# A change to a kernel

A Trainium2 kernel in raw Bass. Each change is traced through the code before it is run; then its result is given, and at the end why.

## The inputs

From the reference program:

~~~python
kernel_name = 'mk_xattn_ffn_d1_seqx_r8_fab4b9'
~~~

The reference program's inputs, by name, type and shape:

~~~text
x: float32 [32, 64, 512]
ctx_4096: float32 [32, 64, 512]
L0_ffn_gate_w: float32 [16, 512]
L0_ffn_w_gate_up: float32 [16, 256, 512]
L0_ffn_w_down: float32 [16, 512, 128]
L0_ffn_shared_w_gate_up: float32 [1024, 512]
L0_ffn_shared_w_down: float32 [512, 512]
~~~

## The kernel

This version passes the check below. Parts that the changes do not touch are left out, as marked.

~~~python
from contextlib import ExitStack
import numpy as np
import concourse.bass as bass
from concourse import mybir
F32 = mybir.dt.float32
F32R = mybir.dt.float32r
I32 = mybir.dt.int32
U32 = mybir.dt.uint32
ALU = mybir.AluOpType
ACT = mybir.ActivationFunctionType
AX = mybir.AxisListType
P = 128
SEQS, L, D = 32, 64, 512
TOKENS = SEQS * L
PAIRS = TOKENS // P
KB = D // P
TOPK = 8
SEGS = 2 * KB
E = 16
INTER = 128
SHARED = 512
SB = SHARED // P
CHOICES = 2
SLOT_TILES = (CHOICES * TOKENS + E * (P - 1)) // P
JW = SLOT_TILES + 1
RING = 4
EXPERT = KB * 2 * INTER + D
DOWN = KB * 2 * INTER
SLOT = 2 * EXPERT
ROWS_LOW, ROWS_HIGH = 4, 8
ROWS = ROWS_LOW + ROWS_HIGH
XG = 6
GROUPS = 4
GT = PAIRS // GROUPS
EPS = 1e-5
EVEN = 96
HALF = 64
TAKEN = -3.0e38
YTILES = 10
YBUFS = YTILES * CHOICES
SPLIT_FIRST = 2
def angles(odd):
    t, r = np.arange(L)[:, None], np.arange(32)[None, :]
    return t, np.pi * (2 * r + odd) * t / L
# ... lines 45 to 58 left out
def inverse(odd, sign, scale):
    t, angle = angles(odd)
    re, im = 2 * np.cos(angle).T / L, 2 * np.sin(angle).T / L
    out = np.stack([re - sign * im, sign * im, -re])
    if not odd:
        out[0, 0], out[1, 0], out[2, 0] = 1 / L, (-1.0) ** t[:, 0] / L, 0.0
    return out * scale
def mixed(context):
    (e0, e1, e2), (o0, o1, o2) = forward(0, context), forward(1, context)
    first, rest = np.concatenate([e0, e1, e2, o0], axis=1), np.zeros((P, P))
    for s in range(2):
        rest[s * L:(s + 1) * L, s * L:(s + 1) * L] = np.concatenate([o1, o2], axis=1)
    return np.concatenate([first, first]), rest
def unmixed():
    (e0, e1, e2), (o0, o1, o2) = inverse(0, -1, 0.5), inverse(1, -1, 0.5)
    rest = np.zeros((P, P))
    for s in range(2):
        rest[s * L:(s + 1) * L, s * L:(s + 1) * L] = np.concatenate([o1, o2])
    return np.concatenate([e0, e1, e2, o0]), rest
CONSTANTS = [
# ... lines 79 to 84 left out
EARLY = 3 + 4 * P
def constants():
    p = np.arange(P)
    values = {
# ... lines 89 to 92 left out
        "count": np.tile(p, (P, 1)), "tile_edge": np.tile(np.where(np.arange(E) > 0, P * np.arange(E), -1), (P, 1)),
# ... lines 94 to 97 left out
def build(nc, x, ctx, consts, gate, w_experts, sh_gu, sh_down, out):
    with ExitStack() as stack:
        def sb(name, shape, dt=F32):
            return stack.enter_context(nc.sbuf_tensor(name, shape, dt))
        def over(tenants):
            held = ExitStack()
            made = [held.enter_context(nc.sbuf_tensor(n, [P, w], dt)) for n, w, dt in tenants]
            held.close()
            return made
        sems = {}
        def sem(name):
            sems[name] = stack.enter_context(nc.semaphore(name))
            return sems[name]
        def wait(eng, s, value):
            if not (isinstance(value, int) and value <= 0):
                eng.wait_ge(s, value)
        def apart(eng, passed):
            eng.sem_inc(passed, 1)
        x2_rows = nc.dram_tensor("x2_rows", [TOKENS, D], F32, kind="Internal").ap()
        x_slots = nc.dram_tensor("x_slots", [SLOT_TILES * P, D], F32, kind="Internal").ap()
        y_rows = nc.dram_tensor("y_rows", [SLOT_TILES * P, D], F32, kind="Internal").ap()
        const_sb = sb("const_sb", [P, consts.shape[1]])
        at, C = 0, {}
        for name, width in CONSTANTS:
            C[name] = const_sb[:, at:at + width]
            at += width
        resid = sb("resid", [P, PAIRS * D])
        x2T_lo, = over([("x2T_lo", PAIRS * KB * P, F32R)])
        x2T = sb("x2T", [P, PAIRS * KB * P])
        shgu_hi, shgu_lo = (sb(n, [P, KB * 2 * SHARED], F32R) for n in ("shgu_hi", "shgu_lo"))
        shd_hi, shd_lo = (sb(n, [P, SB * D], F32R) for n in ("shd_hi", "shd_lo"))
        xgT_hi, xgT_lo = (sb(n, [P, 2 * D], F32R) for n in ("xgT_hi", "xgT_lo"))
        gate_sb = sb("gate_sb", [P, KB * E])
        xg_sb = sb("xg_sb", [P, 2 * D])
        silu_sb = sb("silu_sb", [P, D])
        RAW = KB * 2 * SHARED + SB * D
        shgu_sb, shd_sb, arena = over([("shgu_sb", KB * 2 * SHARED, F32), ("shd_sb", SB * D, F32), ("arena", 21 * D, F32)])
        _, sh_act, act_hi, act_lo, tokens_hi, spare, totals_cumul = over([
            ("shared_raw", RAW, F32), ("sh_act", SB * D, F32), ("act_hi", SB * D, F32R), ("act_lo", SB * D, F32R),
            ("tokens_hi", GT * D, F32R), ("spare", GT * D, F32), ("totals_cumul", D, F32)])
        _, rows_low = over([("rows_below", RAW + 2 * SB * D, F32), ("rows_low", ROWS_LOW * D, F32)])
        ring_f32, = over([("ring_f32", RING * SLOT, F32)])
        ring = sb("ring", [P, RING * SLOT], F32R)
        sb("ring_rest", [P, RAW + 21 * D - RING * SLOT])
        b_at = [0]
        def cut():
            b_at[0] += 1
            return arena[:, (b_at[0] - 1) * D:b_at[0] * D]
        ctx_halves = (xgT_hi[:, 0:D], xgT_lo[:, 0:D])
        matrices_halves = (xgT_hi[:, D:D + 2 * P], xgT_lo[:, D:D + 2 * P])
        ctx_in = [cut(), cut()]
        xn = silu_sb[:, :]
        ctx_first = [[cut() for _ in range(2)] for _ in range(3)]
        ctx_rest = [cut() for _ in range(3)]
        products_in = [cut(), cut()]
        expz, lagw, lagwT = cut(), cut(), cut()
        out_prod = [cut(), cut()]
        w_rest = cut()
        x2n = [cut(), cut()]
        x2T_tile = [xg_sb[:, 0:D], xg_sb[:, D:2 * D]]
        assert b_at[0] == 21
        totals = totals_cumul[:, 0:E * PAIRS]
        cumul = totals_cumul[:, E * PAIRS:2 * E * PAIRS]
        assert SB * P == D and GT == SB
        def tile_of(tensor, p):
            return tensor[:, bass.ds(p * D, D)]
        def act_block(m):
            return sh_act.rearrange("p (t m n) -> p t m n", t=GT, m=SB)[:, :, m]
        raw = [where[:, 0:EXPERT] for where in (x2T, spare)]
        xg = [where[:, EXPERT:EXPERT + D] for where in (x2T, spare)] + [tile_of(x2T, t) for t in range(GT, 2 * GT)]
        assert EXPERT + D <= GT * D and len(xg) == XG
        y_out = [xg_sb[:, i * D:(i + 1) * D] for i in range(2)]
        xgT_halves = [[half[:, i * D:(i + 1) * D] for half in (xgT_hi, xgT_lo)] for i in range(2)]
# ... lines 171 to 175 left out
        def row_place(t):
            return t if t < ROWS_LOW else ROWS_LOW + (t - ROWS_LOW) % ROWS_HIGH
        def row_turn(t):
            return 1 if t < ROWS else 2
        def row_buffer(t):
            i = row_place(t)
            return rows_low[:, i * D:(i + 1) * D] if i < ROWS_LOW else shgu_sb[:, (i - ROWS_LOW) * D:(i - ROWS_LOW + 1) * D]
        def slot(e):
            return ring[:, e % RING * SLOT:(e % RING + 1) * SLOT]
# ... lines 185 to 220 left out
        bank = [stack.enter_context(nc.psum_tensor(f"bank{i}", [P, D], F32)) for i in range(8)]
        ps_rest, ps_in0, ps_in1, ps_corr, ps_T, ps_w0, ps_w1, ps_out = bank
        ps_in, ps_w = (ps_in0, ps_in1), (ps_w0, ps_w1)
        ps_xgT, ps_gu, ps_y, ps_actT = bank[1:3], bank[6:8], bank[3:5], bank[5]
        ps_gate, ps_up, ps_shared = (bank[1], bank[6]), bank[2], (bank[0], bank[5], bank[3], bank[4])
        ps_rank, ps_total = bank[3], bank[4]
        early_loaded, const_loaded = sem("early_loaded"), sem("const_loaded")
        x_loaded, ctx_loaded = [sem("x_loaded0"), sem("x_loaded1")], [sem("ctx_loaded0"), sem("ctx_loaded1")]
        gate_loaded, shgu_loaded, shd_loaded = sem("gate_loaded"), sem("shgu_loaded"), sem("shd_loaded")
        x2_stored = [sem("x2_stored0"), sem("x2_stored1")]
        stats_done = [sem("x_stats_done"), sem("resid_stats_done")]
        meanvar_ready = [sem("x_meanvar_ready"), sem("resid_meanvar_ready")]
        veps_ready = [sem("x_veps_ready"), sem("resid_veps_ready")]
        root_ready = [sem("x_root_ready"), sem("resid_root_ready")]
        rstd_ready = [sem("x_rstd_ready"), sem("resid_rstd_ready")]
        matrices_hi_ready, matrices_lo_ready = sem("matrices_hi_ready"), sem("matrices_lo_ready")
        ctx_hi_ready, ctx_lo_ready = sem("ctx_hi_ready"), sem("ctx_lo_ready")
        xn_ready, x_spectrum = sem("xn_ready"), sem("x_spectrum")
        ctx_first_psum, ctx_first_ready = sem("ctx_first_psum"), sem("ctx_first_ready")
        ctx_rest_psum, ctx_rest_ready = sem("ctx_rest_psum"), sem("ctx_rest_ready")
        products_ready, corr_psum = sem("products_ready"), sem("corr_psum")
        maxima_ready, top_neg_ready, top_diff_ready = sem("maxima_ready"), sem("top_neg_ready"), sem("top_diff_ready")
        lags_marked, top_exp_ready = sem("lags_marked"), sem("top_exp_ready")
        exp_ready, top_sum_ready, masked = sem("exp_ready"), sem("top_sum_ready"), sem("masked")
        top_r_ready = sem("top_r_ready")
        lagw_ready, lagwT_psum, lagwT_ready = sem("lagw_ready"), sem("lagwT_psum"), sem("lagwT_ready")
        w_first_psum, w_rest_psum, w_rest_ready = sem("w_first_psum"), sem("w_rest_psum"), sem("w_rest_ready")
        out_rest_ready = sem("out_rest_ready")
        out_products_ready, out_psum, resid_ready = sem("out_products_ready"), sem("out_psum"), sem("resid_ready")
        x2n_ready, x2T_psum, x2T_ready, x2T_kept = sem("x2n_ready"), sem("x2T_psum"), sem("x2T_ready"), sem("x2T_kept")
        logits_psum, logits_ready = sem("logits_psum"), sem("logits_ready")
# ... lines 252 to 254 left out
        zeros_ready, slots_zeroed = sem("zeros_ready"), sem("slots_zeroed")
# ... lines 256 to 276 left out
        def all_scattered(eng):
            for t in range(PAIRS - ROWS, PAIRS):
                eng.wait_ge(rows_scattered[row_place(t)], 16 * CHOICES * row_turn(t))
            for t in range(ROWS_LOW):
                eng.wait_ge(rows_scattered[row_place(t)], 16 * CHOICES)
        def by_tile(ap):
            return ap.rearrange("p (t n) -> p t n", t=GT)
        def by_choice(ap, n):
            return ap.rearrange("p (i l) -> p i l", i=n)
        def weight_block(w, part, m):
            return w[:, :].rearrange("p (c o) -> p c o", c=KB)[:, :, part * SHARED + m * P:part * SHARED + (m + 1) * P]
        WEIGHT_BLOCKS = [(i % 2, i // 2) for i in range(2 * SB)]
        def segs(ap):
            return ap.rearrange("p (s l) -> p s l", s=SEGS)
        def live(n, d):
            return n is None or 0 <= n + d < PAIRS
        def pair(h, b, d):
            return 2 * h + (b + d), (b + d) % 2
        def half(h, b, d):
            return h + (b + d) // 2
        def run(iteration):
            for n in range(-2, PAIRS + 3):
                iteration(n // 2, n % 2, n)
        block = stack.enter_context(nc.Block())
        @block.sync
        def _(sp):
            def load_pair(h, b):
                p = 2 * h + b
                wait(sp, ctx_rest_psum, p - 1)
                wait(sp, stats_done[0], p - 1)
                sp.dma_start(tile_of(resid, p), x[bass.ds(p * P, P), :]).then_inc(x_loaded[b], 16)
                sp.dma_start(ctx_in[b], ctx[bass.ds(p * P, P), :]).then_inc(ctx_loaded[b], 16)
            def iteration(h, b, n):
                if live(n, 2) and n != -2:
                    load_pair(h + 1, b)
                if live(n, -2):
                    p, pb = pair(h, b, -2)
                    sp.wait_ge(x2n_ready, p + 1)
                    sp.dma_start(x2_rows[bass.ds(p * P, P), :], x2n[pb]).then_inc(x2_stored[pb], 16)
                if live(n, 0):
                    for j in range(n * SLOT_TILES // PAIRS, (n + 1) * SLOT_TILES // PAIRS):
                        sp.wait_ge(zeros_ready, 1)
                        sp.dma_start(x_slots[j * P:(j + 1) * P, :], tile_of(x2T, PAIRS - 1)).then_inc(slots_zeroed, 16)
                if n == 2:
                    sp.dma_start(shgu_sb[:, :], sh_gu[:, :]).then_inc(shgu_loaded, 16)
                    sp.dma_start(shd_sb[:, :], sh_down[:, :]).then_inc(shd_loaded, 16)
            sp.dma_start(tile_of(resid, 0), x[0:P, :]).then_inc(x_loaded[0], 16)
            sp.dma_start(const_sb[:, 0:EARLY], consts[:, 0:EARLY]).then_inc(early_loaded, 16)
            sp.dma_start(ctx_in[0], ctx[0:P, :]).then_inc(ctx_loaded[0], 16)
            sp.dma_start(const_sb[:, EARLY:], consts[:, EARLY:]).then_inc(const_loaded, 16)
            sp.dma_start(gate_sb[:, :], gate[:, :]).then_inc(gate_loaded, 16)
            run(iteration)
# ... lines 329 to 337 left out
            def load_slots(j):
                wait(sp, xgT_psum, j - XG + 1)
                sp.dma_start(xg[j % XG], x_slots[j * P:(j + 1) * P, :]).then_inc(xg_loaded[j % XG], 16)
            def store_y(j):
                sp.wait_ge(y_ready, j + 1)
                sp.dma_start(y_rows[j * P:(j + 1) * P, :], y_out[j % 2]).then_inc(y_stored[j % 2], 16)
# ... lines 344 to 350 left out
            with sp.Fori(0, PAIRS) as t:
                sp.wait_ge(y_added, t + 1)
                sp.wait_ge(sh_added, t + 1)
                sp.dma_start(out[bass.ds(t * P, P), :], tile_of(resid, t)).then_inc(out_stored, 16)
            sp.wait_ge(out_stored, 16 * PAIRS)
        @block.tensor
        def _(pe):
            mm = nc.tensor.matmul
            def split_product(ps, a, b, start, stop):
                terms = ((0, 0), (0, 1), (1, 0))
                for n, (i, k) in enumerate(terms):
                    last = mm(ps, a[i], b[k], start=start and n == 0, stop=stop and n == len(terms) - 1)
                return last
            def of_halves(halves, pick):
                return tuple(pick(half) for half in halves)
            def each_sequence(psums, w, data, width):
                for s in range(2):
                    rows = slice(s * HALF, (s + 1) * HALF)
                    last = mm(psums[s][0:width, :], w[rows, 0:width], data[rows, :], start=True, stop=True)
                return last
            def iteration(h, b, n):
                if n == 0:
                    pe.wait_ge(const_loaded, 16)
                    pe.wait_ge(gate_loaded, 16)
                if live(n, 0):
                    pe.wait_ge(products_ready, n + 1)
                    wait(pe, masked, n)
                    for c in range(KB):
                        for s in range(2):
                            at = c * P + s * L
                            last = mm(ps_corr[:, at:at + L], products_in[s][0:EVEN, c * P:(c + 1) * P], C["corr"][0:EVEN, :],
                                      start=True, stop=True)
                    last.then_inc(corr_psum, 1)
                if n == PAIRS:
                    shared_half(0, 0, 0, range(2, KB))
                if live(n, -1):
                    pe.wait_ge(lagw_ready, n)
                    wait(pe, x2T_ready, n - 2)
                    for c in range(KB):
                        cols = slice(c * P, (c + 1) * P)
                        last = nc.tensor.transpose(ps_T[:, cols], lagw[:, cols], C["identity"])
                    last.then_inc(lagwT_psum, 1)
                if n == PAIRS + 1:
                    shared_half(0, 0, 1, range(2, KB))
                    shared_half(0, 1, 0, range(2))
                if n == PAIRS + 2:
                    shared_half(0, 1, 0, range(2, 3))
                if live(n, 1):
                    pe.wait_ge(ctx_lo_ready, n + 2)
                    terms = ((0, 0), (0, 1), (1, 0))
                    for k, (i, j) in enumerate(terms):
                        for s in range(2):
                            rows = slice(s * HALF, (s + 1) * HALF)
                            last = mm(ps_in[s][:, :], matrices_halves[i][rows, 0:P], ctx_halves[j][rows, :],
                                      start=k == 0, stop=k == len(terms) - 1)
                    last.then_inc(ctx_first_psum, 1)
                if n == PAIRS - 1:
                    pe.wait_ge(shgu_loaded, 16)
                    pe.wait_ge(x2T_kept, GT)
                    shared_half(0, 0, 0, range(2))
                if live(n, -1):
                    pe.wait_ge(lagwT_ready, n)
                    wait(pe, out_products_ready, n - 1)
                    each_sequence(ps_w, C["first"], lagwT, P).then_inc(w_first_psum, 1)
                    wait(pe, ctx_rest_ready, min(n + 1, PAIRS))
                    mm(ps_rest[:, :], C["rest"], lagwT, start=True, stop=True).then_inc(w_rest_psum, 1)
                if live(n, -3):
                    pb = (n - 3) % 2
                    pe.wait_ge(x2T_ready, n - 2)
                    wait(pe, resid_ready, min(n - 1, PAIRS))
                    for c in range(KB):
                        last = mm(ps_out[:, 0:E], x2T_tile[pb][:, c * P:(c + 1) * P], gate_sb[:, c * E:(c + 1) * E],
                                  start=c == 0, stop=c == KB - 1)
                    last.then_inc(logits_psum, 1)
                if live(n, 1):
                    pe.wait_ge(xn_ready, n + 2)
                    pe.wait_ge(ctx_first_ready, n + 2)
                    each_sequence(ps_in, C["first"], xn, EVEN).then_inc(x_spectrum, 1)
                    wait(pe, w_rest_ready, n)
                    split_product(ps_rest[:, :], of_halves(matrices_halves, lambda w: w[:, P:2 * P]), ctx_halves,
                                  True, True).then_inc(ctx_rest_psum, 1)
                if n == PAIRS:
                    shared_half(0, 0, 1, range(2))
                if live(n, -1):
                    wait(pe, resid_ready, n - 1)
                    wait(pe, logits_ready, n - 2)
                    pe.wait_ge(out_products_ready, n)
                    for s in range(2):
                        mm(ps_out[s * HALF:(s + 1) * HALF, :], C["out_first"], out_prod[s], start=True, stop=False, skip_group_check=True)
                    pe.wait_ge(out_rest_ready, n)
                    mm(ps_out[:, :], C["out_rest"], w_rest, start=False, stop=True, skip_group_check=True).then_inc(out_psum, 1)
                if live(n, -2):
                    pe.wait_ge(x2n_ready, n - 1)
                    wait(pe, lagwT_ready, min(n, PAIRS))
                    for c in range(KB):
                        cols = slice(c * P, (c + 1) * P)
                        last = nc.tensor.transpose(ps_T[:, cols], x2n[n % 2][:, cols], C["identity"])
                    last.then_inc(x2T_psum, 1)
            def shared_tokens(g, c, where=x2T):
                cols = where[:, bass.ds(g * GT * D, GT * D)]
                return cols.rearrange("p (t c n) -> p c t n", t=GT, c=KB)[:, c]
            def shared_half(g, m, part, blocks=range(KB)):
                ps, done, read = ((ps_gate[m % 2], sh_gate_psum, sh_silu), (ps_up, sh_up_psum, sh_act_ready))[part]
                if 0 in blocks:
                    wait(pe, read, g * SB + m + part - 1)
                for c in blocks:
                    col = c * 2 * SHARED + part * SHARED + m * P
                    last = mm(ps[:, :].rearrange("p (t n) -> p t n", t=GT), shgu_sb[:, col:col + P], shared_tokens(g, c),
                              start=c == 0, stop=c == KB - 1)
                if KB - 1 in blocks:
                    last.then_inc(done, 1)
            def shared_down(g, t):
                if t == 0:
                    pe.wait_ge(sh_act_ready, (g + 1) * SB)
                for m in range(SB):
                    last = mm(ps_shared[t][:, :], sh_act[:, (t * SB + m) * P:(t * SB + m + 1) * P],
                              shd_sb[:, m * D:(m + 1) * D], start=m == 0, stop=m == SB - 1)
                last.then_inc(sh_out_psum, 1)
# ... lines 469 to 491 left out
            def split_down_early(g):
                for t in range(2):
                    for m in range(SB - 1):
                        split_down_part(g, t, m)
                for t in range(2):
                    split_down_part(g, t, SB - 1)
            def split_down_late(g, t):
                for m in range(SB):
                    split_down_part(g, t, m)
            pe.wait_ge(matrices_lo_ready, 1)
            run(iteration)
            shared_half(0, 1, 0, range(3, KB))
            pe.wait_ge(logits_ready, PAIRS)
            shared_half(0, 1, 1)
            pe.wait_ge(chosen_ready, 1)
            mm(ps_rank[:, 0:PAIRS * E], C["earlier"], chosen_any, start=True, stop=True)
            mm(ps_total[:, 0:PAIRS * E], C["ones"], chosen_any, start=True, stop=True).then_inc(counts_psum, 1)
            shared_half(0, 2, 0)
            shared_half(0, 2, 1)
            shared_half(0, 3, 0)
            shared_half(0, 3, 1)
            pe.wait_ge(shd_loaded, 16)
            shared_down(0, 0)
            shared_down(0, 1)
            pe.wait_ge(pos_ready, 1)
            shared_down(0, 2)
            shared_down(0, 3)
            for i, (part, m) in enumerate(WEIGHT_BLOCKS):
                pe.wait_ge(weights_lo_ready, i + 1)
                split_half(1, m, part)
            def transposes(j):
                pe.wait_ge(xg_loaded[j % XG], 16 * (j // XG + 1))
                wait(pe, xgT_lo_ready, j - 1)
                for c in range(KB):
                    cols = slice(c * P, (c + 1) * P)
                    last = nc.tensor.transpose(ps_xgT[j % 2][:, cols], xg[j % XG][:, cols], C["identity"])
                last.then_inc(xgT_psum, 1)
            def weights_at(j):
                return pe.value_load(tile_at[0:1, j:j + 1], min_val=0, max_val=(RING - 1) * SLOT)
            def of_expert(at, first, width):
                return tuple(ring[:, bass.ds(at + (half * EXPERT + first), width)] for half in range(2))
            def gate_up(j, at):
                pe.wait_ge(xgT_lo_ready, j + 1)
                for c in range(KB):
                    last = split_product(ps_gu[j % 2][:, 0:2 * INTER],
                                         of_halves(xgT_halves[j % 2], lambda x: x[:, c * P:(c + 1) * P]),
                                         of_expert(at, c * 2 * INTER, 2 * INTER), c == 0, c == KB - 1)
                last.then_inc(gu_psum, 1)
            def turn_act(j):
                pe.wait_ge(act_ready, j + 1)
                wait(pe, actT_lo_ready, j)
                nc.tensor.transpose(ps_actT[:, 0:P], act_sb[j % 2], C["identity"]).then_inc(actT_psum, 1)
            def down(j, at):
                pe.wait_ge(actT_lo_ready, j + 1)
                wait(pe, y_ready, j - 1)
                split_product(ps_y[j % 2][:, :], actT_halves[j % 2], of_expert(at, DOWN, D), True, True).then_inc(expert_tiles, 1)
            pe.wait_ge(down_lo_ready, SB)
            split_down_early(1)
# ... lines 550 to 586 left out
        def _(act):
            copy = nc.scalar.copy
            def shared_silu(g, m):
                n = g * SB + m
                act.wait_ge(sh_gate_psum, n + 1)
                wait(act, sh_act_ready, n)
                nc.scalar.activation(silu_sb[:, :], ps_gate[m % 2][:, :], ACT.Silu).then_inc(sh_silu, 1)
            def normalise(which, dst, src, p, done):
                act.wait_ge(rstd_ready[which], p + 1)
                nc.scalar.activation(dst, src, ACT.Identity, bias=shift[which][:, :], scale=rstd[which][:, :]).then_inc(done, 1)
            def weights_hi(first, last):
                for part, m in WEIGHT_BLOCKS[first:last]:
                    copy(weight_block(shgu_hi, part, m), weight_block(shgu_sb, part, m)).then_inc(weights_hi_ready, 1)
            def iteration(h, b, n):
                if live(n, -3):
                    act.wait_ge(x2T_psum, n - 2)
                    wait(act, x2T_kept, n - 4)
                    wait(act, logits_psum, n - 4)
                    copy(x2T_tile[(n - 3) % 2], ps_T[:, :]).then_inc(x2T_ready, 1)
                if n == PAIRS + 2:
                    act.wait_ge(x2T_ready, PAIRS)
                    act.wait_ge(slots_zeroed, 16 * SLOT_TILES)
                    copy(tile_of(x2T, PAIRS - 1), x2T_tile[(PAIRS - 1) % 2]).then_inc(x2T_kept, 1)
                if live(n, -1):
                    act.wait_ge(lagwT_psum, n)
                    wait(act, w_rest_psum, n - 1)
                    copy(lagwT, ps_T[:, :]).then_inc(lagwT_ready, 1)
                if live(n, 1):
                    act.wait_ge(ctx_first_psum, n + 2)
                    wait(act, out_products_ready, n - 1)
                    copy(ctx_first[(n + 1) % 3][0], ps_in[0][:, :])
                    copy(ctx_first[(n + 1) % 3][1], ps_in[1][:, :]).then_inc(ctx_first_ready, 1)
                if n == PAIRS + 1:
                    shared_silu(0, 0)
                if live(n, 0):
                    act.wait_ge(top_neg_ready, n + 1)
                    lags = segs(ps_corr[:, :])
                    for s in range(SEGS):
                        last = nc.scalar.activation(segs(expz)[:, s], lags[:, s], ACT.Exp, bias=top_neg[:, s:s + 1], scale=1.0)
                    last.then_inc(exp_ready, 1)
                    act.wait_ge(top_diff_ready, n + 1)
                    nc.scalar.activation(top_e[:, :], top_e[:, :], ACT.Exp).then_inc(top_exp_ready, 1)
                if live(n, -1):
                    act.wait_ge(w_rest_psum, n)
                    wait(act, out_psum, n - 1)
                    copy(w_rest, ps_rest[:, :]).then_inc(w_rest_ready, 1)
                if live(n, -3):
                    act.wait_ge(logits_psum, n - 2)
                    copy(logits[:, (n - 3) * E:(n - 2) * E], ps_out[:, 0:E]).then_inc(logits_ready, 1)
                if live(n, -2):
                    wait(act, x2T_psum, n - 3)
                    wait(act, x2_stored[n % 2], 16 * ((n - 2) // 2))
                    normalise(1, x2n[n % 2], tile_of(resid, n - 2), n - 2, x2n_ready)
                if live(n, 1):
                    act.wait_ge(ctx_rest_psum, n + 2)
                    wait(act, out_rest_ready, n - 1)
                    copy(ctx_rest[(n + 1) % 3], ps_rest[:, :]).then_inc(ctx_rest_ready, 1)
                if live(n, 2):
                    p = n + 2
                    act.wait_ge(ctx_loaded[p % 2], 16 * (p // 2 + 1))
                    wait(act, ctx_rest_psum, p)
                    copy(ctx_halves[0], ctx_in[p % 2]).then_inc(ctx_hi_ready, 1)
                    wait(act, x_spectrum, p)
                    normalise(0, xn, tile_of(resid, p), p, xn_ready)
                if n == PAIRS - 1:
                    act.wait_ge(shgu_loaded, 16)
                    weights_hi(0, 2)
                if n == PAIRS:
                    weights_hi(2, 5)
                if n == PAIRS + 1:
                    weights_hi(5, 8)
            act.wait_ge(early_loaded, 16)
            copy(matrices_halves[0], C["context"]).then_inc(matrices_hi_ready, 1)
            run(iteration)
            def down_weights_hi(m):
                copy(shd_hi[:, m * D:(m + 1) * D], shd_sb[:, m * D:(m + 1) * D]).then_inc(down_hi_ready, 1)
            def split_tokens_hi(g, tiles=range(GT)):
                for t in tiles:
                    wait(act, sh_up_psum, g * SB if g > 1 else 0)
                    copy(tokens_hi[:, t * D:(t + 1) * D], tile_of(x2T, g * GT + t)).then_inc(tokens_hi_ready, 1)
            def split_act_hi(g, m):
                wait(act, sh_out_psum, g * GT)
                act.wait_ge(sh_act_ready, g * SB + m + 1)
                copy(by_tile(act_halves[0][:, m * D:(m + 1) * D]), act_block(m)).then_inc(act_hi_ready, 1)
            def slots_hi(j):
                act.wait_ge(xgT_psum, j + 1)
                wait(act, gu_psum, j - 1)
                copy(xgT_halves[j % 2][0], ps_xgT[j % 2][:, :]).then_inc(xgT_hi_ready, 1)
            def expert_silu(j):
                act.wait_ge(gu_psum, j + 1)
                wait(act, act_ready, j - 1)
                nc.scalar.activation(silu_e[j % 2], ps_gu[j % 2][:, 0:INTER], ACT.Silu).then_inc(silu_ready, 1)
            def expert_act_hi(j):
                act.wait_ge(actT_psum, j + 1)
                if j >= 2:
                    act.wait_ge(expert_tiles, j)
                copy(actT_halves[j % 2][0], ps_actT[:, 0:P]).then_inc(actT_hi_ready, 1)
            def copy_y(j):
                act.wait_ge(expert_tiles, j + 2)
                wait(act, y_stored[j % 2], 16 * (j // 2))
                copy(y_out[j % 2], ps_y[j % 2][:, :]).then_inc(y_ready, 1)
            def first_experts_hi(e):
                act.wait_ge(raw_loaded[e], 16)
                copy(slot(e)[:, 0:EXPERT], raw[e]).then_inc(first_hi, 1)
            shared_silu(0, 1)
            split_tokens_hi(1)
            act.wait_ge(shd_loaded, 16)
            for m in range(SB):
                down_weights_hi(m)
            shared_silu(0, 2)
            shared_silu(0, 3)
            act.wait_ge(route_diff, 1)
            nc.scalar.activation(r_exp[:, :], r_exp[:, :], ACT.Exp).then_inc(route_exp, 1)
# ... lines 700 to 733 left out
        def _(dve):
            tt, ts, stt = nc.vector.tensor_tensor, nc.vector.tensor_scalar, nc.vector.scalar_tensor_tensor
            def shared_multiply(g, m):
                dve.wait_ge(sh_silu, g * SB + m + 1)
                dve.wait_ge(sh_up_psum, g * SB + m + 1)
                tt(act_block(m), by_tile(ps_up[:, :]), by_tile(silu_sb[:, :]), ALU.mult).then_inc(sh_act_ready, 1)
            def moments(which, src, p):
                nc.vector.bn_stats(stats[which][:, :], src).then_inc(stats_done[which], 1)
                dve.wait_ge(stats_done[which], p + 1)
                apart(dve, dve_passed)
                nc.vector.bn_aggr(meanvar[which][:, :], stats[which][:, :]).then_inc(meanvar_ready[which], 1)
            def iteration(h, b, n):
                if live(n, -2):
                    p = n - 2
                    dve.wait_ge(out_psum, p + 1)
                    tt(tile_of(resid, p), ps_out[:, :], tile_of(resid, p), ALU.add).then_inc(resid_ready, 1)
                    dve.wait_ge(resid_ready, p + 1)
                    apart(dve, dve_passed)
                    moments(1, tile_of(resid, p), p)
                if n == PAIRS + 1:
                    shared_multiply(0, 0)
                lags, tops = segs(ps_corr[:, :]), segs(top_v[:, :])
                if live(n, 0):
                    dve.wait_ge(corr_psum, n + 1)
                    apart(dve, dve_passed)
                    for s in range(SEGS):
                        last = nc.vector.max(tops[:, s], lags[:, s])
                    last.then_inc(maxima_ready, 1)
                if live(n, 2):
                    p = n + 2
                    wait(dve, xn_ready, p)
                    dve.wait_ge(x_loaded[p % 2], 16 * (p // 2 + 1))
                    apart(dve, dve_passed)
                    moments(0, tile_of(resid, p), p)
                if live(n, -1):
                    p = n - 1
                    dve.wait_ge(w_first_psum, p + 1)
                    tt(out_prod[0], ps_w[0][:, :], ctx_first[p % 3][0], ALU.mult)
                    tt(out_prod[1], ps_w[1][:, :], ctx_first[p % 3][1], ALU.mult).then_inc(out_products_ready, 1)
                if live(n, 0):
                    dve.wait_ge(maxima_ready, n + 1)
                    dve.wait_ge(exp_ready, n + 1)
                    apart(dve, dve_passed)
                    for s in range(SEGS):
                        last = nc.vector.match_replace(lags[:, s], tops[:, s], lags[:, s], TAKEN)
                    last.then_inc(lags_marked, 1)
                    dve.wait_ge(top_exp_ready, n + 1)
                    nc.vector.reduce_sum(top_s[:, :], segs(top_e[:, :]), axis=AX.X).then_inc(top_sum_ready, 1)
                    wait(dve, lagwT_psum, n)
                    dve.wait_ge(lags_marked, n + 1)
                    stt(lagw, ps_corr[:, :], TAKEN, expz, ALU.is_equal, ALU.mult).then_inc(masked, 1)
                    dve.wait_ge(top_sum_ready, n + 1)
                    nc.vector.reciprocal(top_r[:, :], top_s[:, :]).then_inc(top_r_ready, 1)
                if live(n, 1):
                    dve.wait_ge(x_spectrum, n + 2)
                    for s in range(2):
                        last = tt(products_in[s][0:EVEN, :], ps_in[s][0:EVEN, :], ctx_first[(n + 1) % 3][s][0:EVEN, :], ALU.mult)
                    last.then_inc(products_ready, 1)
                if n == -2:
                    dve.wait_ge(matrices_hi_ready, 1)
                    tt(matrices_halves[1], C["context"], matrices_halves[0].bitcast(F32), ALU.subtract).then_inc(matrices_lo_ready, 1)
                    dve.wait_ge(ctx_hi_ready, 1)
                    tt(ctx_halves[1], ctx_in[0], ctx_halves[0].bitcast(F32), ALU.subtract).then_inc(ctx_lo_ready, 1)
            run(iteration)
            dve.wait_ge(const_loaded, 16)
            steps = [0]
            def then(ins):
                steps[0] += 1
                ins.then_inc(route_step, 1)
                dve.wait_ge(route_step, steps[0])
            def by_expert(ap):
                return ap.rearrange("p (t e) -> p t e", e=E)
            def expert_major(ap):
                return ap.rearrange("p (e t) -> p e t", e=E)
            def over(ap, dims, axis):
                return ap.unsqueeze(axis).to_broadcast(dims)
# ... lines 810 to 816 left out
            for t in range(PAIRS):
                last = nc.vector.max_index(idx[:, t], vals[:, t], log_t[:, t])
            tt(r_exp[:, :], vals[:, :, 1], vals[:, :, 0], ALU.subtract).then_inc(route_diff, 1)
            then(last)
            idxf = r_idxf[:, :].rearrange("p (k t) -> p k t", k=CHOICES)
# ... lines 822 to 827 left out
            def shared_add(g, t):
                dve.wait_ge(sh_out_psum, g * GT + t + 1)
                dst = tile_of(resid, g * GT + t)
                tt(dst, ps_shared[t][:, :], dst, ALU.add).then_inc(sh_added, 1)
# ... lines 832 to 864 left out
            then(nc.vector.tensor_scalar(tile_slot[:, :], tile_i[:, :], RING - 1, None, ALU.bitwise_and))
            nc.vector.tensor_scalar(tile_at[:, :], tile_slot[:, :], float(SLOT), None, ALU.mult).then_inc(tables_ready, 1)
            shared_multiply(0, 3)
            def add_result(turn):
                t, k = turn // CHOICES, turn % CHOICES
                dst = tile_of(resid, t)
                if k == 0:
                    dve.wait_ge(y_gathered[t % YTILES], 16 * CHOICES * (t // YTILES + 1))
                    stt(dst, y_in[turn % YBUFS], r_w[:, t:t + 1], dst, ALU.mult, ALU.add).then_inc(y_half_added, 1)
                else:
                    dve.wait_ge(y_half_added, t + 1)
                    stt(dst, y_in[turn % YBUFS], r_w[:, PAIRS + t:PAIRS + t + 1], dst, ALU.mult, ALU.add).then_inc(y_added, 1)
            def add_results(first, last):
                for turn in range(first, last):
                    add_result(turn)
            def rest(dst, src, hi, done, hi_ready, value):
                dve.wait_ge(hi_ready, value)
                tt(dst, src, hi.bitcast(F32), ALU.subtract).then_inc(done, 1)
            def split_tokens_lo(g, tiles=range(GT)):
                for t in tiles:
                    rest(tile_of(x2T_lo, g * GT + t), tile_of(x2T, g * GT + t), tokens_hi[:, t * D:(t + 1) * D],
                         tokens_lo_ready, tokens_hi_ready, (g - 1) * GT + t + 1)
            def split_act_lo(g, m):
                cols = slice(m * D, (m + 1) * D)
                rest(by_tile(act_halves[1][:, cols]), act_block(m), by_tile(act_halves[0][:, cols]),
                     act_lo_ready, act_hi_ready, (g - 1) * SB + m + 1)
            def slots_lo(j):
                dve.wait_ge(expert_split, dve.value_load(tile_need[0:1, j:j + 1], min_val=1, max_val=E))
                apart(dve, dve_passed)
                rest(xgT_halves[j % 2][1], ps_xgT[j % 2][:, :], xgT_halves[j % 2][0], xgT_lo_ready, xgT_hi_ready, j + 1)
            def expert_multiply(j):
                dve.wait_ge(silu_ready, j + 1)
                wait(dve, actT_psum, j - 1)
                tt(act_sb[j % 2], ps_gu[j % 2][:, INTER:2 * INTER], silu_e[j % 2], ALU.mult).then_inc(act_ready, 1)
            def expert_act_lo(j):
                rest(actT_halves[j % 2][1], ps_actT[:, 0:P], actT_halves[j % 2][0], actT_lo_ready, actT_hi_ready, j + 1)
            def down_weights_lo(m):
                cols = slice(m * D, (m + 1) * D)
                rest(shd_lo[:, cols], shd_sb[:, cols], shd_hi[:, cols], down_lo_ready, down_hi_ready, m + 1)
            def first_experts_lo(e):
                hi, lo = (slot(e)[:, half * EXPERT:(half + 1) * EXPERT] for half in range(2))
                rest(lo, raw[e], hi, expert_split, first_hi, e + 1)
# ... lines 907 to 958 left out
        def _(pool):
            def root(which, p):
# ... lines 961 to 967 left out
                pool.wait_ge(root_ready[which], p + 1)
                tt(shift[which][:, :], negmean[which][:, :], rstd[which][:, :], ALU.mult).then_inc(rstd_ready[which], 1)
            def rest(dst, src, hi, done, hi_ready, value):
                pool.wait_ge(hi_ready, value)
                nc.gpsimd.tensor_tensor(dst, src, hi.bitcast(F32), ALU.subtract).then_inc(done, 1)
            def weights_lo(first, last):
                for i, (part, m) in list(enumerate(WEIGHT_BLOCKS))[first:last]:
                    rest(*(weight_block(w, part, m) for w in (shgu_lo, shgu_sb, shgu_hi)), weights_lo_ready, weights_hi_ready, i + 1)
            def iteration(h, b, n):
                tt = nc.gpsimd.tensor_tensor
                if live(n, -2):
                    root(1, n - 2)
                if live(n, 0):
                    pool.wait_ge(maxima_ready, n + 1)
                    tops = segs(top_v[:, :])
                    tt(top_neg[:, :].unsqueeze(2), tops[:, :, 0:1], C["minus_one"].unsqueeze(1).to_broadcast([P, SEGS, 1]), ALU.mult).then_inc(top_neg_ready, 1)
                    tt(segs(top_e[:, :]), tops, tops[:, :, 0:1].to_broadcast([P, SEGS, TOPK]), ALU.subtract).then_inc(top_diff_ready, 1)
                if live(n, 2):
                    root(0, n + 2)
                if live(n, -3) and n != PAIRS + 2:
                    pool.wait_ge(x2T_ready, n - 2)
                    nc.gpsimd.tensor_copy(tile_of(x2T, n - 3), x2T_tile[(n - 3) % 2]).then_inc(x2T_kept, 1)
                if live(n, -1):
                    pool.wait_ge(w_rest_ready, n)
                    tt(w_rest, w_rest, ctx_rest[(n - 1) % 3], ALU.mult).then_inc(out_rest_ready, 1)
                if live(n, 0):
                    pool.wait_ge(masked, n + 1)
                    pool.wait_ge(top_r_ready, n + 1)
                    w = segs(lagw)
                    tt(w, w, top_r[:, :].unsqueeze(2).to_broadcast([P, SEGS, L]), ALU.mult).then_inc(lagw_ready, 1)
                if live(n, 2) and n != -2:
                    p = n + 2
                    pool.wait_ge(ctx_hi_ready, p + 1)
                    tt(ctx_halves[1], ctx_in[p % 2], ctx_halves[0].bitcast(F32), ALU.subtract).then_inc(ctx_lo_ready, 1)
                if n == PAIRS - 1:
                    weights_lo(0, 2)
                if n == PAIRS:
                    weights_lo(2, 5)
                if n == PAIRS + 1:
                    weights_lo(5, 8)
            nc.gpsimd.memset(tile_of(x2T, PAIRS - 1), 0.0).then_inc(zeros_ready, 1)
            pool.wait_ge(early_loaded, 16)
            run(iteration)
            def load_raw(e):
                nc.gpsimd.dma_start(raw[e % 2], w_experts[:, e * EXPERT:(e + 1) * EXPERT]).then_inc(raw_loaded[e % 2], 16)
# ... lines 1013 to 1023 left out
            def split_expert(e):
                pool.wait_ge(raw_loaded[e % 2], 16 * (e // 2 + 1))
                hi, lo = (slot(e)[:, half * EXPERT:(half + 1) * EXPERT] for half in range(2))
                nc.gpsimd.tensor_copy(hi, raw[e % 2]).then_inc(expert_hi, 1)
                rest(lo, raw[e % 2], hi, expert_split, expert_hi, e + 1 - SPLIT_FIRST)
                if e + 2 < E:
                    pool.wait_ge(expert_split, e + 1)
                    load_raw(e + 2)
# ... lines 1032 to 1047 left out
def kernel(x, ctx_4096, L0_ffn_gate_w, L0_ffn_w_gate_up, L0_ffn_w_down, L0_ffn_shared_w_gate_up, L0_ffn_shared_w_down):
    import concourse.bacc as bacc
    from concourse.bass_utils import run_bass_kernel_spmd
    def blocks(w):
        w = np.asarray(w)
        return np.ascontiguousarray(w.reshape(w.shape[0], w.shape[1] // P, P).transpose(2, 1, 0)).reshape(P, -1)
# ... lines 1054 to 1066 left out
    args = [nc.dram_tensor(n, a.shape, F32, kind="ExternalInput").ap() for n, a in arrays.items()]
    out = nc.dram_tensor("result", (TOKENS, D), F32, kind="ExternalOutput").ap()
# ... lines 1069 to 1072 left out
~~~

## The check

Each version is built for the chip and then run in the instruction-level simulator with its race detector on. The run must end, and the outputs must be finite and agree with the reference within bounds. A version can fail by a data race, a semaphore race, a deadlock, NaN or inf, wrong values, a read of memory that it has not written, or a refusal by the build. The simulator fills memory that was never written with NaN and refuses most reads of bytes that still belong to an earlier tile.

## Change 1, to the kernel above

~~~diff
--- before.py
+++ after.py
@@ -121,6 +121,7 @@
         for name, width in CONSTANTS:
             C[name] = const_sb[:, at:at + width]
             at += width
+        lag_columns = const_sb[:, 3:3 + 2 * P]
         resid = sb("resid", [P, PAIRS * D])
         x2T_lo, = over([("x2T_lo", PAIRS * KB * P, F32R)])
         x2T = sb("x2T", [P, PAIRS * KB * P])
@@ -144,13 +145,15 @@
             b_at[0] += 1
             return arena[:, (b_at[0] - 1) * D:b_at[0] * D]
         ctx_halves = (xgT_hi[:, 0:D], xgT_lo[:, 0:D])
+        lag_halves = (shd_hi[:, 0:D], shd_lo[:, 0:D])
+        lag_matrices = (shd_hi[:, D:D + 2 * P], shd_lo[:, D:D + 2 * P])
         matrices_halves = (xgT_hi[:, D:D + 2 * P], xgT_lo[:, D:D + 2 * P])
         ctx_in = [cut(), cut()]
         xn = silu_sb[:, :]
         ctx_first = [[cut() for _ in range(2)] for _ in range(3)]
         ctx_rest = [cut() for _ in range(3)]
         products_in = [cut(), cut()]
-        expz, lagw, lagwT = cut(), cut(), cut()
+        expz, lagw, _ = cut(), cut(), cut()
         out_prod = [cut(), cut()]
         w_rest = cut()
         x2n = [cut(), cut()]
@@ -234,6 +237,7 @@
         root_ready = [sem("x_root_ready"), sem("resid_root_ready")]
         rstd_ready = [sem("x_rstd_ready"), sem("resid_rstd_ready")]
         matrices_hi_ready, matrices_lo_ready = sem("matrices_hi_ready"), sem("matrices_lo_ready")
+        lagwT_lo_ready = sem("lagwT_lo_ready")
         ctx_hi_ready, ctx_lo_ready = sem("ctx_hi_ready"), sem("ctx_lo_ready")
         xn_ready, x_spectrum = sem("xn_ready"), sem("x_spectrum")
         ctx_first_psum, ctx_first_ready = sem("ctx_first_psum"), sem("ctx_first_ready")
@@ -317,9 +321,12 @@
                     for j in range(n * SLOT_TILES // PAIRS, (n + 1) * SLOT_TILES // PAIRS):
                         sp.wait_ge(zeros_ready, 1)
                         sp.dma_start(x_slots[j * P:(j + 1) * P, :], tile_of(x2T, PAIRS - 1)).then_inc(slots_zeroed, 16)
-                if n == 2:
-                    sp.dma_start(shgu_sb[:, :], sh_gu[:, :]).then_inc(shgu_loaded, 16)
-                    sp.dma_start(shd_sb[:, :], sh_down[:, :]).then_inc(shd_loaded, 16)
+                if 2 <= n < 2 + 2 * SB:
+                    cols = slice((n - 2) * D, (n - 1) * D)
+                    sp.dma_start(shgu_sb[:, cols], sh_gu[:, cols]).then_inc(shgu_loaded, 16)
+                if 2 + 2 * SB <= n < 2 + 3 * SB:
+                    cols = slice((n - 2 - 2 * SB) * D, (n - 1 - 2 * SB) * D)
+                    sp.dma_start(shd_sb[:, cols], sh_down[:, cols]).then_inc(shd_loaded, 16)
             sp.dma_start(tile_of(resid, 0), x[0:P, :]).then_inc(x_loaded[0], 16)
             sp.dma_start(const_sb[:, 0:EARLY], consts[:, 0:EARLY]).then_inc(early_loaded, 16)
             sp.dma_start(ctx_in[0], ctx[0:P, :]).then_inc(ctx_loaded[0], 16)
@@ -363,6 +370,13 @@
                 return last
             def of_halves(halves, pick):
                 return tuple(pick(half) for half in halves)
+            def split_sequences(psums, w, data):
+                terms = ((0, 0), (0, 1), (1, 0))
+                for k, (i, j) in enumerate(terms):
+                    for s in range(2):
+                        rows = slice(s * HALF, (s + 1) * HALF)
+                        last = mm(psums[s][:, :], w[i][rows, 0:P], data[j][rows, :], start=k == 0, stop=k == len(terms) - 1)
+                return last
             def each_sequence(psums, w, data, width):
                 for s in range(2):
                     rows = slice(s * HALF, (s + 1) * HALF)
@@ -372,6 +386,11 @@
                 if n == 0:
                     pe.wait_ge(const_loaded, 16)
                     pe.wait_ge(gate_loaded, 16)
+                if -1 <= n <= 1:
+                    pe.wait_ge(zeros_ready, 1)
+                    zeros = tile_of(x2T, PAIRS - 1)
+                    for _ in range(4 if n == -1 else 2):
+                        mm(ps_out[:, :], zeros[:, 0:P], zeros, start=True, stop=True)
                 if live(n, 0):
                     pe.wait_ge(products_ready, n + 1)
                     wait(pe, masked, n)
@@ -397,23 +416,11 @@
                     shared_half(0, 1, 0, range(2, 3))
                 if live(n, 1):
                     pe.wait_ge(ctx_lo_ready, n + 2)
-                    terms = ((0, 0), (0, 1), (1, 0))
-                    for k, (i, j) in enumerate(terms):
-                        for s in range(2):
-                            rows = slice(s * HALF, (s + 1) * HALF)
-                            last = mm(ps_in[s][:, :], matrices_halves[i][rows, 0:P], ctx_halves[j][rows, :],
-                                      start=k == 0, stop=k == len(terms) - 1)
-                    last.then_inc(ctx_first_psum, 1)
+                    split_sequences(ps_in, matrices_halves, ctx_halves).then_inc(ctx_first_psum, 1)
                 if n == PAIRS - 1:
-                    pe.wait_ge(shgu_loaded, 16)
+                    pe.wait_ge(shgu_loaded, 16 * 2 * SB)
                     pe.wait_ge(x2T_kept, GT)
                     shared_half(0, 0, 0, range(2))
-                if live(n, -1):
-                    pe.wait_ge(lagwT_ready, n)
-                    wait(pe, out_products_ready, n - 1)
-                    each_sequence(ps_w, C["first"], lagwT, P).then_inc(w_first_psum, 1)
-                    wait(pe, ctx_rest_ready, min(n + 1, PAIRS))
-                    mm(ps_rest[:, :], C["rest"], lagwT, start=True, stop=True).then_inc(w_rest_psum, 1)
                 if live(n, -3):
                     pb = (n - 3) % 2
                     pe.wait_ge(x2T_ready, n - 2)
@@ -422,6 +429,13 @@
                         last = mm(ps_out[:, 0:E], x2T_tile[pb][:, c * P:(c + 1) * P], gate_sb[:, c * E:(c + 1) * E],
                                   start=c == 0, stop=c == KB - 1)
                     last.then_inc(logits_psum, 1)
+                if live(n, -1):
+                    pe.wait_ge(lagwT_lo_ready, n)
+                    wait(pe, out_products_ready, n - 1)
+                    split_sequences(ps_w, lag_matrices, lag_halves).then_inc(w_first_psum, 1)
+                    wait(pe, ctx_rest_ready, min(n + 1, PAIRS))
+                    split_product(ps_rest[:, :], of_halves(lag_matrices, lambda w: w[:, P:2 * P]), lag_halves,
+                                  True, True).then_inc(w_rest_psum, 1)
                 if live(n, 1):
                     pe.wait_ge(xn_ready, n + 2)
                     pe.wait_ge(ctx_first_ready, n + 2)
@@ -441,7 +455,7 @@
                     mm(ps_out[:, :], C["out_rest"], w_rest, start=False, stop=True, skip_group_check=True).then_inc(out_psum, 1)
                 if live(n, -2):
                     pe.wait_ge(x2n_ready, n - 1)
-                    wait(pe, lagwT_ready, min(n, PAIRS))
+                    wait(pe, lagwT_lo_ready, min(n, PAIRS))
                     for c in range(KB):
                         cols = slice(c * P, (c + 1) * P)
                         last = nc.tensor.transpose(ps_T[:, cols], x2n[n % 2][:, cols], C["identity"])
@@ -510,7 +524,7 @@
             shared_half(0, 2, 1)
             shared_half(0, 3, 0)
             shared_half(0, 3, 1)
-            pe.wait_ge(shd_loaded, 16)
+            pe.wait_ge(shd_loaded, 16 * SB)
             shared_down(0, 0)
             shared_down(0, 1)
             pe.wait_ge(pos_ready, 1)
@@ -610,7 +624,7 @@
                 if live(n, -1):
                     act.wait_ge(lagwT_psum, n)
                     wait(act, w_rest_psum, n - 1)
-                    copy(lagwT, ps_T[:, :]).then_inc(lagwT_ready, 1)
+                    copy(lag_halves[0], ps_T[:, :]).then_inc(lagwT_ready, 1)
                 if live(n, 1):
                     act.wait_ge(ctx_first_psum, n + 2)
                     wait(act, out_products_ready, n - 1)
@@ -649,7 +663,7 @@
                     wait(act, x_spectrum, p)
                     normalise(0, xn, tile_of(resid, p), p, xn_ready)
                 if n == PAIRS - 1:
-                    act.wait_ge(shgu_loaded, 16)
+                    act.wait_ge(shgu_loaded, 16 * 2 * SB)
                     weights_hi(0, 2)
                 if n == PAIRS:
                     weights_hi(2, 5)
@@ -657,6 +671,7 @@
                     weights_hi(5, 8)
             act.wait_ge(early_loaded, 16)
             copy(matrices_halves[0], C["context"]).then_inc(matrices_hi_ready, 1)
+            copy(lag_matrices[0], lag_columns).then_inc(matrices_hi_ready, 1)
             run(iteration)
             def down_weights_hi(m):
                 copy(shd_hi[:, m * D:(m + 1) * D], shd_sb[:, m * D:(m + 1) * D]).then_inc(down_hi_ready, 1)
@@ -690,7 +705,7 @@
                 copy(slot(e)[:, 0:EXPERT], raw[e]).then_inc(first_hi, 1)
             shared_silu(0, 1)
             split_tokens_hi(1)
-            act.wait_ge(shd_loaded, 16)
+            act.wait_ge(shd_loaded, 16 * SB)
             for m in range(SB):
                 down_weights_hi(m)
             shared_silu(0, 2)
@@ -742,6 +757,12 @@
                 dve.wait_ge(stats_done[which], p + 1)
                 apart(dve, dve_passed)
                 nc.vector.bn_aggr(meanvar[which][:, :], stats[which][:, :]).then_inc(meanvar_ready[which], 1)
+            def products(n):
+                if live(n, 1):
+                    dve.wait_ge(x_spectrum, n + 2)
+                    for s in range(2):
+                        last = tt(products_in[s][0:EVEN, :], ps_in[s][0:EVEN, :], ctx_first[(n + 1) % 3][s][0:EVEN, :], ALU.mult)
+                    last.then_inc(products_ready, 1)
             def iteration(h, b, n):
                 if live(n, -2):
                     p = n - 2
@@ -759,6 +780,9 @@
                     for s in range(SEGS):
                         last = nc.vector.max(tops[:, s], lags[:, s])
                     last.then_inc(maxima_ready, 1)
+                if live(n, -1):
+                    dve.wait_ge(lagwT_ready, n)
+                    tt(lag_halves[1], ps_T[:, :], lag_halves[0].bitcast(F32), ALU.subtract).then_inc(lagwT_lo_ready, 1)
                 if live(n, 2):
                     p = n + 2
                     wait(dve, xn_ready, p)
@@ -770,6 +794,8 @@
                     dve.wait_ge(w_first_psum, p + 1)
                     tt(out_prod[0], ps_w[0][:, :], ctx_first[p % 3][0], ALU.mult)
                     tt(out_prod[1], ps_w[1][:, :], ctx_first[p % 3][1], ALU.mult).then_inc(out_products_ready, 1)
+                if n == 0:
+                    products(n)
                 if live(n, 0):
                     dve.wait_ge(maxima_ready, n + 1)
                     dve.wait_ge(exp_ready, n + 1)
@@ -784,11 +810,11 @@
                     stt(lagw, ps_corr[:, :], TAKEN, expz, ALU.is_equal, ALU.mult).then_inc(masked, 1)
                     dve.wait_ge(top_sum_ready, n + 1)
                     nc.vector.reciprocal(top_r[:, :], top_s[:, :]).then_inc(top_r_ready, 1)
-                if live(n, 1):
-                    dve.wait_ge(x_spectrum, n + 2)
-                    for s in range(2):
-                        last = tt(products_in[s][0:EVEN, :], ps_in[s][0:EVEN, :], ctx_first[(n + 1) % 3][s][0:EVEN, :], ALU.mult)
-                    last.then_inc(products_ready, 1)
+                if n != 0:
+                    products(n)
+                if n == -1:
+                    dve.wait_ge(matrices_hi_ready, 2)
+                    tt(lag_matrices[1], lag_columns, lag_matrices[0].bitcast(F32), ALU.subtract).then_inc(matrices_lo_ready, 1)
                 if n == -2:
                     dve.wait_ge(matrices_hi_ready, 1)
                     tt(matrices_halves[1], C["context"], matrices_halves[0].bitcast(F32), ALU.subtract).then_inc(matrices_lo_ready, 1)
~~~

### Trace

1. The diff, in order.
   - `lag_columns` is a view of `const_sb` columns 3..258.
   - `lag_halves` and `lag_matrices` are views of `shd_hi`/`shd_lo`, columns 0..511 and 512..767. The name `lagwT` goes, though its cut stays.
   - A semaphore `lagwT_lo_ready` is added.
   - The loads of `shgu_sb` and `shd_sb` become 8 and 4 DMAs, and the waits become 128 and 64.
   - `split_sequences` is new, and the context product now goes through it.
   - Zero matmuls into `ps_out` (bank 7) run at n = -1, 0, 1.
   - The lag products (banks 5, 6, 0) move behind the logits and become three-term.
   - The x2T transposes wait on `lagwT_lo_ready`.
   - ACT copies into `lag_halves[0]` and fills `lag_matrices[0]`. DVE writes `lag_halves[1]` and `lag_matrices[1]`.
   - `products(0)` runs earlier in its iteration.

2. Chunked loads. `shgu_sb` has 4*2*512 = 4096 columns, which is eight chunks of 512 at n = 2..9. `shd_sb` has 4*512 = 2048, four chunks at n = 10..13. Could a wait be met by a partial mixture of increments? The Trainium skill's page on DMA says an intermediate count does not tell which bytes landed. Here every printed wait is for the whole total, 16*8 = 128 or 16*4 = 64, and no further increments exist, so it means all chunks have landed. SP issues the last shgu chunk at n = 9, after at most `x2n_ready` 8. PE needs it at n = 15, so no cycle arises.

3. Zero matmuls. `zeros` is tile 15 of `x2T`, fp32, written whole by the Pool memset that increments `zeros_ready`; PE waits for that. The output is [128, 512] fp32, one bank. Does anybody hold bank 7 then? The first real use is `C["out_first"]` at n = 1, later in PE order, and the logits begin at n = 3. No reader exists before `out_psum` 1. The tile's later overwrite by ACT at n = 18 waits on `x2T_ready` 16, which descends from PE work long after n = 1. The concurrent DMA only reads the tile.

4. The matrices. ACT does two copies incrementing `matrices_hi_ready` to 1 and then 2, behind `early_loaded`; columns 3..258 lie below EARLY = 515. DVE waits 1 at n = -2 and 2 at n = -1, so the new `n == -1` block runs after the old `n == -2` one. `matrices_lo_ready` reaches 1 from the context remainder, as PE expects. Who orders `lag_matrices[1]` before PE reads it at n = 1? PE waits `lagwT_lo_ready` 1, incremented by a later DVE instruction in DVE's strict FIFO, which drains each operation before the next starts. The same wait covers ACT's `lag_matrices[0]`, because DVE waited for 2.

5. Are columns 3..258 `first` followed by `rest`? The `CONSTANTS` lines are left out. What shows: `first` is used at n = -1 without `const_loaded`, so it lies in the early part, with the context's 2P columns. One more P fits, and the name fits `rest`. The order itself cannot be read from the printed lines and remains the one unproved point.

6. First trip of the lag path, n = 1. PE transposes into `ps_T` after `lagw_ready` 1. ACT waits `lagwT_psum` 1 and copies to `lag_halves[0]`, giving `lagwT_ready` 1. DVE then subtracts with one PSUM input, `ps_T`, and one SBUF input, which is legal. PE takes `lagwT_lo_ready` 1, then writes banks 5 and 6, then bank 0 after `ctx_rest_ready` 2. The new operands have the same F32R dtype and shapes as `ctx_halves` and `matrices_halves`.

7. Does bank 4 stay apart? ACT reads it before `lagwT_ready`, and DVE reads it after. PE rewrites it with x2T at n only behind `lagwT_lo_ready` n, updated in the diff. The next lag transposes wait `x2T_ready` n-1 in iteration n+1. For n = 2 that is no wait for x2T, but PE already took `lagwT_lo_ready` 1 at n = 1. At n = 17 the bound is `min(17, 16)` = 16, which is reached.

8. Reuse of the halves. At n = 2 ACT waits `w_rest_psum` 1 before overwriting `lag_halves[0]`; PE's bank 0 group is the last reader of both halves. DVE's overwrite of `lag_halves[1]` follows `lagwT_ready` 2, hence the same event. DVE's own read of the high half precedes PE's products through `lagwT_lo_ready`.

9. After the loop, `down_weights_hi` rewrites `shd_hi` columns 0..2047. ACT at n = 16 waited `w_rest_psum` 16 before copying `w_rest`, so every reader has finished. `down_weights_lo` waits `down_hi_ready`, later still. Both matrices die at the same point, column block 1 included.

10. Could the moved block form a cycle? A middle trip, n = 8. PE goes through corr (`products_ready` 9, DVE's iteration 7), lag transposes, context (`ctx_lo_ready` 10, Pool's iteration 7), logits (`x2T_ready` 6, and `resid_ready` 7 from the start of DVE's iteration 8 on `out_psum` 7), then `lagwT_lo_ready` 8. DVE reaches that subtraction after `resid`, its moments and `corr_psum` 9, all available. ACT's copy needs `lagwT_psum` 8 and `w_rest_psum` 7. None depends on `w_first_psum` 8. At n = 16 corr and the context product fall away and the rest stands.

11. Does the move upset other banks? `ps_w` still waits `out_products_ready` n-1. DVE overwrites `out_prod` after `w_first_psum` n, which PE issues after iteration n-1's output products. Bank 6 is taken by `shared_half(0, 1, 0)` at n = 17, after PE waited `out_products_ready` 16 at n = 16.

12. `products(0)` early. It waits `x_spectrum` 2, which PE gives in iteration 0 after `xn_ready` 2 and `ctx_first_ready` 2. ACT makes the first at n = -1 and the second at n = 0 before the exponentials. Neither needs DVE's `masked`. Its write to `products_in` follows corr(0) on PE, since `x_spectrum` 2 completes later there. For other n the position is the old one.

13. Values: three F32R terms hi·hi + hi·lo + lo·hi approximate the fp32 product, as in the context path, and they fall after the lag selection's maxima. Nothing found fails. The riskiest new access is DVE's second read of `ps_T`, closed by `wait(pe, lagwT_lo_ready, min(n, PAIRS))`. The remaining doubt is the hidden column order, which would give wrong values. The forecast is a pass.

Verdict before the run: it passes the check (chance of passing: 86 in 100).

### Result

The version passed the check. It also gave the right result on a Trainium2 chip.

## Why change 1 passed

A near version failed with a data race:

~~~text
PsumBankConflict: PSUM bank conflict (core 0): DVE READ(bank7) and the earlier PE WRITE(bank7) both use PSUM bank 7, partitions 0-31, and nothing orders them: the earlier instruction is PE instruction #75 and engine DVE is only synchronized with PE instructions through #73.
Prior Instruction I-602 :  PE Matmult out=[dt.float32@bank7_set:[[512, 128], [1, 512]]] in=[dt.float32@x2T_set+7680:[[8192, 128], [1, 512]], dt.float32@x2T_set+7680:[[8192, 128], [1, 128]]] start_tensor_calc=True stop_tensor_calc=True tile_size=(128, 128) tile_position=(0, 0) 
[cut]
~~~

From that version to this one:

~~~diff
--- before.py
+++ after.py
@@ -387,5 +387,5 @@
                     pe.wait_ge(const_loaded, 16)
                     pe.wait_ge(gate_loaded, 16)
-                if -1 <= n <= 2:
+                if -1 <= n <= 1:
                     pe.wait_ge(zeros_ready, 1)
                     zeros = tile_of(x2T, PAIRS - 1)
~~~

The place most easily broken is bank 7, `ps_out`, into which this change adds zero matmuls with no wait on its readers; their only wait is `zeros_ready`.

The guard `if -1 <= n <= 1:` keeps them safe. The last pair is issued at n = 1, ahead of `C["out_first"]` in the same iteration, on the same in-order engine. DVE first touches the bank at n = 2, behind `dve.wait_ge(out_psum, p + 1)` with p = 0. That wait covers everything PE issued up to the `out_rest` matmul of n = 1. PE's next write there, at n = 2, is behind `wait(pe, resid_ready, n - 1)`, value 1.

The near version had `-1 <= n <= 2`. Two more zero matmuls then came at the top of n = 2, after `out_psum` 1 and before that `resid_ready` wait, so DVE's read of pair 0's result met them unordered. The message names the zeros as operand (offset 7680 = 15 * 512, tile 15), bank 7, PE #75, and DVE synchronized only through #73.

The rule comes from the message and the Trainium skill's page on PSUM: two engines on one bank and quadrant need an order. The near version on a chip: not run.

The trace in hindsight. The forecast was right. Step 3 decided it: the first real use of bank 7 is `C["out_first"]` at n = 1, later in PE order, and nothing reads the bank before `out_psum` 1. Step 13 ranked the second `ps_T` read as riskiest, whereas the only near failure shown was in bank 7.

No step's conclusion is found false. One ground in step 4 is too strong: the skill's VectorE page says the drain is not a data-visibility fence and that an instruction which is not held starts earlier, so "drains each operation before the next starts" does not hold in general.

Step 5 rested on the left-out `CONSTANTS` lines: that columns 3..258 hold `first` then `rest` was a guess, and the passing values settle it for this check. The chip run also gave the right result.

To carry over. When filler matmuls are added to a PSUM bank, find the last iteration in which they come before the bank's first real result; one iteration later they need a wait on that result's reader.
